# Rework of the attention start-up: a wider near/far token split, a packed transpose of the row maxima, and separate completion semaphores for the key copies

A Trainium2 kernel in raw Bass, reviewed for correctness before it was run.

## The reference

~~~python
import numpy as np
import jax
import jax.numpy as jnp
def _softmax(x, axis=-1):
    return jax.nn.softmax(x, axis=axis)
def _gelu(x):
    return jax.nn.gelu(x, approximate=True)
def _silu(x):
    return jax.nn.silu(x)
def _sigmoid(x):
    return jax.nn.sigmoid(x)
def _layernorm(x, axis=-1, eps=1e-05):
    m = jnp.mean(x, axis=axis, keepdims=True)
    v = jnp.var(x, axis=axis, keepdims=True)
    return (x - m) / jnp.sqrt(v + eps)
def _scatter_add(tgt, idx, src, axis=0):
    return tgt.at[idx].add(src)
def _segment_sum(src, seg, n):
    return jax.ops.segment_sum(src, seg, n)
kernel_name = 'mk_flamingo_gated_d1_seqx_r8_fd175f'
def setup_inputs(seed: int=0):
    np.random.seed(seed)
    _w = jnp.asarray
    def _rec_inputs():
        import jax
        import jax.numpy as jnp
        _rk = jax.random.key(seed)
        x = 7.22e-05 + 1 * jax.random.normal(jax.random.fold_in(_rk, 1), (8, 128, 256), jnp.float32)
        _lenS = 128 - jax.random.randint(jax.random.fold_in(_rk, 7), (8,), 0, max(1, 128 // 4) + 1, jnp.int32)
        _lenS2 = 128 - jax.random.randint(jax.random.fold_in(_rk, 8), (8,), 0, max(1, 128 // 4) + 1, jnp.int32)
        _ctx_2048P = jax.random.normal(jax.random.fold_in(_rk, 11), (8, 16, 256), jnp.float32)
        _ctx_2048c = jax.random.dirichlet(jax.random.fold_in(_rk, 511), 0.3 * jnp.ones((16,), jnp.float32), (8, 128))
        _ctx_2048t = jnp.einsum('bsk,bkd->bsd', _ctx_2048c, _ctx_2048P)
        _ctx_2048t = _ctx_2048t * jax.lax.rsqrt(jnp.mean(jnp.square(_ctx_2048t)) + 1e-12) * 0.953939
        ctx_2048 = 4.13588e-05 + 0.999923 * (_ctx_2048t + 0.3 * jax.random.normal(jax.random.fold_in(_rk, 611), (8, 128, 256), jnp.float32))
        _validS = jnp.arange(128)[None, :] < _lenS[:, None]
        _validS2 = jnp.arange(128)[None, :] < _lenS2[:, None]
        _causal = jnp.tril(jnp.ones((128, 128), dtype=bool))
        mask_SxS2_bc0 = jnp.logical_not(jnp.broadcast_to(_validS2[0:1, :], (128, 128)))
        mask_BxS2_bk0 = jnp.logical_not(jnp.broadcast_to(_validS2[:, :], (8, 128)))
        _g = jax.random.normal(jax.random.fold_in(_rk, 9001), (2, 1), jnp.float32)
        _g = jnp.sign(_g) * jnp.maximum(jnp.abs(_g), 1.0) + (_g == 0) * 1.0
        g_xattn = _g[0]
        g_ffn = _g[1]
        return (x, ctx_2048, mask_SxS2_bc0, mask_BxS2_bk0, g_xattn, g_ffn)
    x, ctx_2048, mask_SxS2_bc0, mask_BxS2_bk0, g_xattn, g_ffn = _rec_inputs()
    def _L0_xattn_setup():
        import jax, jax.numpy as jnp
        import numpy as np
        B, LQ, LKV = (4, 128, 128)
        HID, H, G = (256, 32, 8)
        HD = HID // H
        HPG = H // G
        key = jax.random.key(seed)
        ks = jax.random.split(key, 10)
        s = 0.02
        inp = {'X': jax.random.normal(ks[0], (B, LQ, HID), jnp.float32), 'encoder_output': jax.random.normal(ks[1], (B, LKV, HID), jnp.float32), 'causal_mask': jnp.triu(jnp.ones((LQ, LKV), bool), 1), 'padding_mask': jnp.zeros((B, LKV), bool).at[B // 2:, LKV - LKV // 4:].set(True), 'Wq': jax.random.normal(ks[2], (HID, HID), jnp.float32) * s, 'bq': jnp.zeros((HID,), jnp.float32), 'Wk': jax.random.normal(ks[3], (G * HD, HID), jnp.float32) * s, 'bk': jnp.zeros((G * HD,), jnp.float32), 'Wv': jax.random.normal(ks[4], (G * HD, HID), jnp.float32) * s, 'bv': jnp.zeros((G * HD,), jnp.float32), 'Wo': jax.random.normal(ks[5], (HID, HID), jnp.float32) * s, 'bo': jnp.zeros((HID,), jnp.float32)}
        return inp
    _L0_xattn_all = _L0_xattn_setup()
    _L0_xattn_in = {k: v for k, v in _L0_xattn_all.items() if k in ('Wq', 'bq', 'Wk', 'bk', 'Wv', 'bv', 'Wo', 'bo')}
    del _L0_xattn_all
    def _L0_ffn_setup():
        import jax, jax.numpy as jnp
        import numpy as np
        B, T, D, F, E, K = (2, 128, 256, 96, 16, 2)
        key = jax.random.key(seed)
        k0, k1, k2, k3, k4 = jax.random.split(key, 5)
        scale = 0.02
        return {'x': jax.random.normal(k0, (B, T, D), dtype=jnp.float32), 'router_w': jax.random.normal(k1, (D, E), dtype=jnp.float32) * scale, 'gate_w': jax.random.normal(k2, (E, D, F), dtype=jnp.float32) * scale, 'up_w': jax.random.normal(k3, (E, D, F), dtype=jnp.float32) * scale, 'down_w': jax.random.normal(k4, (E, F, D), dtype=jnp.float32) * scale}
    _L0_ffn_all = _L0_ffn_setup()
    _L0_ffn_in = {k: v for k, v in _L0_ffn_all.items() if k in ('router_w', 'gate_w', 'up_w', 'down_w')}
    del _L0_ffn_all
    return {'x': x, 'ctx_2048': ctx_2048, 'mask_SxS2_bc0': mask_SxS2_bc0, 'mask_BxS2_bk0': mask_BxS2_bk0, 'g_xattn': g_xattn, 'g_ffn': g_ffn, 'L0_xattn_Wq': _L0_xattn_in['Wq'], 'L0_xattn_bq': _L0_xattn_in['bq'], 'L0_xattn_Wk': _L0_xattn_in['Wk'], 'L0_xattn_bk': _L0_xattn_in['bk'], 'L0_xattn_Wv': _L0_xattn_in['Wv'], 'L0_xattn_bv': _L0_xattn_in['bv'], 'L0_xattn_Wo': _L0_xattn_in['Wo'], 'L0_xattn_bo': _L0_xattn_in['bo'], 'L0_ffn_router_w': _L0_ffn_in['router_w'], 'L0_ffn_gate_w': _L0_ffn_in['gate_w'], 'L0_ffn_up_w': _L0_ffn_in['up_w'], 'L0_ffn_down_w': _L0_ffn_in['down_w']}
def reference(x, ctx_2048, mask_SxS2_bc0, mask_BxS2_bk0, g_xattn, g_ffn, L0_xattn_Wq, L0_xattn_bq, L0_xattn_Wk, L0_xattn_bk, L0_xattn_Wv, L0_xattn_bv, L0_xattn_Wo, L0_xattn_bo, L0_ffn_router_w, L0_ffn_gate_w, L0_ffn_up_w, L0_ffn_down_w):
    import jax
    import jax.numpy as jnp
    def _L0_xattn_ref(X, encoder_output, causal_mask, padding_mask, Wq, bq, Wk, bk, Wv, bv, Wo, bo):
        import jax, jax.numpy as jnp
        import numpy as np
        B, LQ, LKV = (4, 128, 128)
        HID, H, G = (256, 32, 8)
        HD = HID // H
        HPG = H // G
        b = X.shape[0]
        q = X @ Wq.T + bq
        k = encoder_output @ Wk.T + bk
        v = encoder_output @ Wv.T + bv
        q = q.reshape(b, LQ, G, HPG, HD).transpose(0, 2, 3, 1, 4)
        k = k.reshape(b, LKV, G, HD).transpose(0, 2, 1, 3)
        v = v.reshape(b, LKV, G, HD).transpose(0, 2, 1, 3)
        scores = jnp.einsum('bgrqd,bgkd->bgrqk', q, k) / jnp.sqrt(jnp.float32(HD))
        scores = jnp.where(causal_mask[None, None, None, :, :], -jnp.inf, scores)
        scores = jnp.where(padding_mask[:, None, None, None, :], -jnp.inf, scores)
        w = jax.nn.softmax(scores, axis=-1)
        out = jnp.einsum('bgrqk,bgkd->bgrqd', w, v)
        out = out.reshape(b, H, LQ, HD).transpose(0, 2, 1, 3).reshape(b, LQ, HID)
        return out @ Wo.T + bo
    def _L0_ffn_ref(x, router_w, gate_w, up_w, down_w):
        import jax, jax.numpy as jnp
        import numpy as np
        B, T, D, F, E, K = (2, 128, 256, 96, 16, 2)
        scores = jnp.einsum('btd,de->bte', x, router_w).astype(jnp.float32)
        probs = jax.nn.softmax(scores, axis=-1)
        routing_weights, routing_idx = jax.lax.top_k(probs, K)
        routing_weights = routing_weights / jnp.sum(routing_weights, axis=-1, keepdims=True)
        routing_weights = routing_weights.astype(x.dtype)
        one_hot = jax.nn.one_hot(routing_idx, E, dtype=x.dtype)
        combine = jnp.einsum('btk,btke->bte', routing_weights, one_hot)
        g = jnp.einsum('btd,edf->ebtf', x, gate_w)
        u = jnp.einsum('btd,edf->ebtf', x, up_w)
        h = jax.nn.silu(g) * u
        expert_out = jnp.einsum('ebtf,efd->ebtd', h, down_w)
        out = jnp.einsum('ebtd,bte->btd', expert_out, combine)
        return out
    x = x + jnp.tanh(g_xattn[0]) * _L0_xattn_ref(_layernorm(x, axis=-1), ctx_2048, mask_SxS2_bc0, mask_BxS2_bk0, L0_xattn_Wq, L0_xattn_bq, L0_xattn_Wk, L0_xattn_bk, L0_xattn_Wv, L0_xattn_bv, L0_xattn_Wo, L0_xattn_bo)
    x = x + jnp.tanh(g_ffn[0]) * _L0_ffn_ref(_layernorm(x, axis=-1), L0_ffn_router_w, L0_ffn_gate_w, L0_ffn_up_w, L0_ffn_down_w)
    return x
_drawn_inputs = setup_inputs
def setup_inputs(seed=0):
    import zlib
    import numpy as np
    out = dict(_drawn_inputs(seed))
    spreads = {'L0_xattn_bq': (0.0, 0.8),
     'L0_xattn_bk': (0.0, 0.8),
     'L0_xattn_bv': (0.0, 0.296),
     'L0_xattn_bo': (0.0, 0.1)}
    factors = {'L0_xattn_Wq': 8.0,
     'L0_xattn_Wk': 8.0,
     'L0_ffn_router_w': 8.0,
     'L0_ffn_gate_w': 8.0,
     'L0_ffn_up_w': 8.0,
     'L0_ffn_down_w': 8.0}
    for name, (base, spread) in spreads.items():
        noise = np.random.default_rng([zlib.crc32(name.encode()), seed]).standard_normal(out[name].shape)
        drawn = base * np.exp(spread * noise) if base else spread * noise
        out[name] = jnp.asarray(drawn.astype(out[name].dtype))
    for name, factor in factors.items():
        out[name] = (out[name] * factor).astype(out[name].dtype)
    return out
~~~

## The kernel before

This version passed the check below.

Parts that the change does not touch are left out, as marked.

~~~python
import numpy as np
from contextlib import ExitStack
import concourse.bass as bass
from concourse import mybir
P = 128
NB = 8
L = 128
NT = NB * L
D = 256
DC = D // P
HD = 8
G = 8
R = 4
GH = G // 2
QR = GH * HD
NQ = 2
TH = NT // NQ
TPH = NB // NQ
E = 16
F = 96
EPS = 1e-5
BIG = float(2 ** 100)
SCALE = 1.0 / float(np.sqrt(np.float32(HD)))
VW = 32
KR = 3 * QR + 2 * G
SQ_BANK = (0, 1, 5)
KZ = 3
LEAD = 12
RAMP = (8, 9, 11, 13, 15, 17, 19)
CH = NB * G
FT = E * F // P
UL = 3
WR = 4
CR = 3
GUC = 2 * DC * P
C_ID, C_G, C_IOTA, C_EPS, C_MH, C_E, C_N = 0, 128, 144, 160, 168, 176, 180
# ... lines 37 to 41 left out
ALU = mybir.AluOpType
ACT = mybir.ActivationFunctionType
X = mybir.AxisListType.X
# ... lines 45 to 62 left out
def build(nc, x, ctx_in, m_qk, m_pad, g_x, g_f, Wq, bq, Wk, bk, Wv, bv, Wo, bo, Rw, Gw, Uw, Dw, consts, pick, out):
    es = ExitStack()
    with es:
        def sb(name, shape, dt=F32):
            return es.enter_context(nc.sbuf_tensor(name, shape, dt))
        def sem(name):
            return es.enter_context(nc.semaphore(name))
# ... lines 70 to 79 left out
        NQW, NKW = DC * D, DC * P
# ... lines 81 to 88 left out
        NBC = 2 * R + 5
        bperm = sb("bperm", [NBC, P])
        bias = sb("bias", [P, 16])
        q4 = sb("q4", [P, 2, R, NT], F32R)
        k4 = sb("k4", [P, 2, NT], F32R)
        kz = sb("kz", [P, KZ, G, L], F32R)
        vT = sb("vT", [P, NT])
        vz = sb("vz", [P, NB, G, VW])
        mqk_u = sb("mqk_u", [P, L], U8)
# ... lines 98 to 100 left out
        cmask = sb("cmask", [P, NB, L], BF16)
        qc_lo = sb("qc_lo", [P, DC, TH], F32R)
        qc_hi = [xn[:, 0:TPH].bitcast(F32R).rearrange("p b d -> p (b d)").rearrange("p (c n) -> p c n", c=DC),
                 cT[0][:].rearrange("p c n -> p (c n)")[:, 0:DC * TH].rearrange("p (c n) -> p c n", c=DC)]
        bo_b = sb("bo_b", [P, D])
        gate = sb("gate", [P, 2])
        tg = sb("tg", [P, 2])
        stats = sb("stats", [P, NB, 6])
        mv = sb("mv", [P, NB, 2])
        vare = sb("vare", [P, NB])
        rstd = sb("rstd", [P, NB])
        nmr = sb("nmr", [P, NB])
        mneg = sb("mneg", [P, R, G])
        mt = sb("mt", [P, R, KR], F32R)
        pT = sb("pT", [P, 2, G // 2, R * L])
        o_sb = sb("o_sb", [P, R * L])
        rden = sb("rden", [P, R, G])
        an = sb("an", [P, G, R, HD])
        aT = [sb(f"aT{i}", [P, DC, L], F32R) for i in range(2)]
        s16 = vT
        sn = sb("sn", [P, NB, E])
        top = sb("top", [P, NB, 8])
        topi = sb("topi", [P, NB, 8], U32)
        topf = sb("topf", [P, NB, 8])
        dif = sb("dif", [P, NB])
        e2 = sb("e2", [P, NB])
# ... lines 127 to 133 left out
        p_flat = pT[:].rearrange("p h j n -> p (h j n)")
        q_flat = q4[:].rearrange("p h r n -> p (h r n)")
        act_g = p_flat[:, 0:2 * TH].rearrange("p (s n) -> p s n", s=2)
        h_su = p_flat[:, 2 * TH:(2 + UL) * TH].rearrange("p (s n) -> p s n", s=UL)
        h_all = p_flat[:, (2 + UL) * TH:(3 + UL) * TH]
        hh = q_flat[:, 0:2 * TH].rearrange("p (s n) -> p s n", s=2)
        hl = q_flat[:, 2 * TH:4 * TH].rearrange("p (s n) -> p s n", s=2)
        comb_t = sb("comb_t", [E, NT])
# ... lines 142 to 149 left out
        comb_d = nc.dram_tensor("comb_d", (E, NT), F32).ap()
        bank = [es.enter_context(nc.psum_tensor(f"bank{i}", [P, 512], F32)) for i in range(8)]
# ... lines 152 to 159 left out
        mask_ok = sem("mask_ok")
        xb_ok = sem("xb_ok")
        kz_ok = sem("kz_ok")
        d_rep = [sem(f"d_rep{i}") for i in range(CR)]
        rep_used = sem("rep_used")
        d_comb = [sem(f"d_comb{h}") for h in range(NQ)]
        var_ok = sem("var_ok")
        rstd_ok = sem("rstd_ok")
        xn_ok = sem("xn_ok")
        brow_ok = sem("brow_ok")
        d_qn = [sem(f"d_qn{r}") for r in range(R)]
        d_qc = [sem(f"d_qc{h}") for h in range(NQ)]
        d_kd = sem("d_kd")
        near_hi = sem("near_hi")
        far_hi = sem("far_hi")
        k_near = sem("k_near")
        q_near = sem("q_near")
        job_done = sem("job_done")
        job_hi = sem("job_hi")
        job_lo = sem("job_lo")
        q_lo = sem("q_lo")
        k_ok = sem("k_ok")
        v_ok = sem("v_ok")
        mt_ok = sem("mt_ok")
        s_done = sem("s_done")
        max_ok = sem("max_ok")
        m_parts = sem("m_parts")
        st_done = sem("st_done")
        p_done = sem("p_done")
# ... lines 189 to 204 left out
        PHASE_A = [("wkv",), ("c", 0, 0), ("c", 0, 1), ("wq",), ("x", 0, 0), ("x", 0, 1), ("bias",), ("kv", 0),
                   ("q", 0, 0), ("q", 0, 1), ("MT", 0)]
        AT_SLOT = {("vn", 0): 0, ("c", 1, 0): 0, ("c", 1, 1): 1, ("kv", 1): 3, ("x", 1, 0): 7, ("x", 1, 1): 8,
                   ("q", 1, 0): 9, ("q", 1, 1): 10, ("wo",): 12, ("vn", 1): 16}
        NORM_SLOT = {}
# ... lines 210 to 218 left out
        ROUTE = {"SC": (48, 73), "SN": (49, 75), "best": (51, 76), "weights": (53, 77), "CT": (55, 79)}
# ... lines 220 to 222 left out
        ORDER = [(t, h) for h in range(NQ) for t in range(WR)] + [(t, h) for t in range(WR, FT) for h in range(NQ)]
        LASTN = {t: max(n for n, (u, _) in enumerate(ORDER) if u == t) for t in range(FT)}
        UP_SLOT = {0: 64, 1: 66, 2: 70, 3: 74, 4: 77, 5: 80, 6: 81}
        WEIGH_SLOT = {0: 66, 1: 70, 2: 74, 3: 77, 4: 83}
        DOWN_SLOT = {0: 68, 1: 72, 2: 76, 3: 78}
        SLOTS = 84
        LATER = sorted(AT_SLOT, key=lambda j: AT_SLOT[j])
        JOBS = PHASE_A + LATER
        NA = len(PHASE_A)
# ... lines 232 to 237 left out
        ln = {j: n for n, j in enumerate(j for j in JOBS if j[0] not in ("MT", "q", "kv"))}
        def emptied(j):
            if j[0] == "MT":
                return mt_ok, j[1] + 1
# ... lines 242 to 246 left out
        A_BANK = (2, 3, 4, 5, 6, 7, 2, 4, 3, 6, 7, 7)
        BANK = {j: A_BANK[n] if n < NA else 6 + n % 2 for n, j in enumerate(JOBS)}
# ... lines 249 to 255 left out
                return G
            return RAMP[s] if s < len(RAMP) else min(CH, LEAD + s + 1)
        def ahead(s):
            return range(issued(s - 1), issued(s))
        def jobs_at(s):
            return [j for j in LATER if AT_SLOT.get(j) == s]
        def takes_at(s):
            return jobs_at(s - 1)
        def toks(t):
            return slice(t * L, (t + 1) * L)
        def half(h):
            return slice(h * TH, (h + 1) * TH)
        NEAR, FAR = slice(0, L), slice(L, TH)
        def pieces(t):
            out_, at = [], P * t
            while at < P * (t + 1):
                e = at // F
                n = min((e + 1) * F, P * (t + 1)) - at
                out_.append((e, at - e * F, at - e * F + n, at - P * t))
                at += n
            return out_
        block = es.enter_context(nc.Block())
        @block.sync
        def _(sp):
            sp.dma_start(x_sb[:, 0:2, :], x[0:2].rearrange("b p d -> p b d")).then_inc(d_x0, 16)
# ... lines 281 to 291 left out
            sp.dma_start(bperm[2 * R + 2:2 * R + 3, :].rearrange("a (u n) -> a u n", u=2),
                         bv.rearrange("(a n) -> a n", a=1).unsqueeze(1).to_broadcast([1, 2, 64])).then_inc(d_b, 16)
            sp.dma_start(gate[:, 0:1], g_x.rearrange("(a n) -> a n", a=1).to_broadcast([P, 1])).then_inc(d_gate, 16)
            sp.dma_start(gate[:, 1:2], g_f.rearrange("(a n) -> a n", a=1).to_broadcast([P, 1])).then_inc(d_gate, 16)
            sp.dma_start(bo_b[:], bo.rearrange("(a n) -> a n", a=1).to_broadcast([P, D])).then_inc(d_bo, 16)
            sp.dma_start(pad_u[:], m_pad.rearrange("(a b) k -> a (b k)", a=1).to_broadcast([P, NB * L])).then_inc(d_mask, 16)
            sp.dma_start(mqk_u[:], m_qk).then_inc(d_mask, 16)
            def copy_near(r):
                sp.wait_ge(near_hi, 2 + 2 * (r + 1))
                sp.dma_start(q4[2 * QR:3 * QR, :, r, NEAR].bitcast(F32), q4[0:QR, :, r, NEAR].bitcast(F32)).then_inc(d_qn[r], 16)
            def spread_queries(h):
                at = FAR if h == 0 else slice(0, TH)
                to = slice(h * TH + at.start, h * TH + at.stop)
                if h == 0:
                    sp.wait_ge(far_hi, 2 + DC)
                else:
                    sp.wait_ge(job_hi, hn["q", 1, DC - 1] + 1)
                for k, qc in ((0, qc_hi[h]), (2, qc_hi[h]), (1, qc_lo[:])):
                    if k == 1:
                        sp.wait_ge(*emptied(("q", h, DC - 1)))
                    for i in range(4):
                        sp.dma_start(q4[k * QR:(k + 1) * QR, i % 2, i // 2::2, to].bitcast(F32),
                                     qc[i * QR:(i + 1) * QR, :, at].bitcast(F32)).then_inc(d_qc[h], 16)
            sp.wait_ge(d_x, 16)
            sp.dma_start(x_sb[:, TPH:NB, :], x[TPH:NB].rearrange("b p d -> p b d")).then_inc(d_x, 16)
            sp.wait_ge(d_ctx, 16)
            sp.dma_start(c_sb[:, TPH:NB, :], ctx_in[TPH:NB].rearrange("b p d -> p b d")).then_inc(d_ctx, 16)
            sp.dma_start(wo_n[:], Wo.rearrange("(o p) d -> p o d", p=P)).then_inc(d_wo, 16)
            sp.dma_start(rw_n[:], Rw.rearrange("(c p) e -> p c e", p=P)).then_inc(d_rw, 16)
            for r in range(R):
                copy_near(r)
            sp.wait_ge(far_hi, 2)
            sp.dma_start(k4[QR:2 * QR, :, FAR].bitcast(F32), k4[0:QR, :, FAR].bitcast(F32)).then_inc(d_kd, 16)
            spread_queries(0)
            sp.wait_ge(job_hi, hn["kv", 1] + 2)
            sp.dma_start(k4[QR:2 * QR, :, TH:NT].bitcast(F32), k4[0:QR, :, TH:NT].bitcast(F32)).then_inc(d_kd, 16)
            spread_queries(1)
            sp.wait_ge(job_done, jn["c", 1, 1] + 1)
            sp.wait_ge(mask_ok, 2)
            def load_tile(t):
                if t >= WR:
                    sp.wait_ge(wd_ok, t - WR + 1)
                s = t % WR
                for m, W in enumerate((Gw, Uw)):
                    for e, f0, f1, at in pieces(t):
                        sp.dma_start(raw_gu[:, s, m, :, at:at + f1 - f0],
                                     W[e, :, f0:f1].rearrange("(c p) f -> p c f", p=P)).then_inc(d_raw[s], 16)
                sp.dma_start(raw_d[:, s], Dw.rearrange("e f d -> (e f) d")[t * P:(t + 1) * P]).then_inc(d_raw[s], 16)
            def repeat_weights(n):
                t, h = ORDER[n]
                if t == 0:
                    sp.wait_ge(*emptied(("CT", h)))
                    sp.dma_start(comb_d[:, half(h)], comb_t[:, half(h)]).then_inc(d_comb[h], 16)
                    sp.wait_ge(d_comb[h], 16)
                if n >= CR:
                    sp.wait_ge(rep_used, n - CR + 1)
                for e, f0, f1, at in pieces(t):
                    sp.dma_start(c_rep[at:at + f1 - f0, n % CR],
                                 comb_d[e:e + 1, half(h)].to_broadcast([f1 - f0, TH])).then_inc(d_rep[n % CR], 16)
            for t in range(2 * WR):
                load_tile(t)
# ... lines 353 to 367 left out
        def _(pool):
# ... lines 369 to 373 left out
            def inverse_deviation(k, t0, n):
# ... lines 375 to 381 left out
                else:
                    power.then_inc(rstd_ok, 1)
            pool.memset(k4[:].bitcast(F32), 1.0)
            pool.memset(zero[:], 0.0).then_inc(pool_init, 1)
            pool.memset(vz[:], 0.0).then_inc(pool_init, 1)
            pool.wait_ge(d_cst, 16)
            inverse_deviation(0, 0, TPH)
            pool.wait_ge(pool_init, 2)
            for sub in range(2):
                pool.memset(vz[:, :, sub::2, 16 * sub + HD:16 * sub + HD + 1], 1.0)
            pool.memset(mt[:].bitcast(F32), 0.0)
            pool.tensor_copy(ident_b[:], ident).then_inc(pool_init, 1)
            def separate_keys(b):
                if b >= KZ:
                    pool.wait_ge(st_done, G * (b - KZ + 1))
                s = b % KZ
                for hf in range(2):
                    if b < 2:
                        pool.wait_ge(k_near if b == 0 else k_ok, hf + 1)
                    if b in (1, TPH):
                        pool.wait_ge(d_kd, 16 * (1 + b // TPH))
                    g = slice(GH * hf, GH * (hf + 1))
                    ins = pool.tensor_tensor(
                        kz[0:KR, s, g],
                        k4[0:KR, hf, toks(b)].bitcast(F32).unsqueeze(1).to_broadcast([KR, GH, L]),
                        cst[0:KR, C_G + GH * hf:C_G + GH * (hf + 1)].unsqueeze(2).to_broadcast([KR, GH, L]), ALU.mult)
                    ins.then_inc(kz_ok, 1)
            pool.wait_ge(masks_f, 2)
            pool.tensor_tensor(cmask[:, 0], padf[:, 0:L], mqk[:], ALU.add).then_inc(mask_ok, 1)
            separate_keys(0)
            step(pool.tensor_scalar(padf[:, L:NB * L], pad_u[:, L:NB * L], -BIG, None, ALU.mult))
            pool.tensor_tensor(cmask[:, 1:NB], padf[:, L:NB * L].rearrange("p (b k) -> p b k", b=NB - 1),
                               mqk[:].unsqueeze(1).to_broadcast([P, NB - 1, L]), ALU.add).then_inc(mask_ok, 1)
            separate_keys(1)
            separate_keys(2)
            pool.wait_ge(tg_ok, 1)
            pool.wait_ge(d_bo, 16)
            step(pool.tensor_tensor(bo_b[:], bo_b[:], tg[:, 0:1].to_broadcast([P, D]), ALU.mult))
            inverse_deviation(1, TPH, TPH)
            def add_bias(b):
# ... lines 422 to 424 left out
            def split_weights(t):
# ... lines 426 to 433 left out
                step(pool.tensor_tensor(w_gu[0][:, s], gu, zero[:].unsqueeze(2).unsqueeze(3).to_broadcast([P, 2, DC, P]), ALU.add))
                pool.tensor_tensor(w_gu[1][:, s], gu, w_gu[0][:, s].bitcast(F32), ALU.subtract).then_inc(w_ok, 1)
                if t >= WR:
                    pool.wait_ge(y_done, 2 * (LASTN[t - WR] + 1))
                step(pool.tensor_tensor(w_d[0][:, s], raw_d[:, s], zero[:].to_broadcast([P, D]), ALU.add))
                pool.tensor_tensor(w_d[1][:, s], raw_d[:, s], w_d[0][:, s].bitcast(F32), ALU.subtract).then_inc(wd_ok, 1)
            for b in range(NB):
                if b + KZ < NB:
                    if b + KZ == TPH:
                        pool.wait_ge(*emptied(("kv", 1)))
                    separate_keys(b + KZ)
                if b == 1:
# ... lines 446 to 460 left out
        def _(sc):
# ... lines 462 to 464 left out
            def high(j):
                sc.wait_ge(job_done, jn[j] + 1)
                ps, k = jbank(j), j[0]
                if k == "wkv":
                    ins = nc.scalar.copy(wkv[0], ps[:, 0:NKW].rearrange("p (c n) -> p c n", c=DC))
                elif k == "wq":
                    for c in range(DC):
                        ins = nc.scalar.copy(wq[0][:, c].rearrange("p (r g d) -> p r g d", r=R, g=G),
                                             ps[:, c * D:(c + 1) * D].rearrange("p (g r d) -> p r g d", g=G, r=R))
                elif k == "wo":
                    ins = nc.scalar.copy(wo[0][:], ps[:].rearrange("p (c n) -> p c n", c=DC))
                elif k in ("c", "x"):
                    ins = nc.scalar.copy((cT if k == "c" else xT)[0][:, j[2], half(j[1])], ps[:])
                elif k == "kv":
                    for hf in range(2):
                        ins = nc.scalar.activation(k4[0:QR, hf, half(j[1])], ps[QR * hf:QR * (hf + 1), :],
                                                   ACT.Identity, bias=bias[QR * hf:QR * (hf + 1), 2 * R + hf:2 * R + hf + 1])
                        if hf == 0:
                            ins.then_inc(job_hi, 1)
                elif k == "q":
                    ins = nc.scalar.activation(qc_hi[1][:, j[2]], ps[:], ACT.Identity,
                                               bias=bias[:, 2 * R + 3 + j[2]:2 * R + 4 + j[2]])
                elif k == "MT":
                    rows = slice(3 * QR, KR)
                    src = ps[rows, :].rearrange("p (r q) -> p r q", r=R)
                    nc.scalar.copy(q4[rows, 0, :, toks(j[1])], src)
                    nc.scalar.copy(q4[rows, 1, :, toks(j[1])], src).then_inc(mt_ok, 1)
                    return
                elif k == "AT":
                    if j[1]:
                        sc.wait_ge(job_done, jn["WO", j[1] - 1] + 1)
                    ins = nc.scalar.copy(aT[0][:], ps[:, 0:D].rearrange("p (c q) -> p c q", c=DC))
                elif k == "YT":
                    ins = nc.scalar.copy(xT[0][:, :, toks(j[1])], ps[:, 0:D].rearrange("p (c q) -> p c q", c=DC))
                ins.then_inc(job_hi, 1)
            def keys_high(at, done):
                for hf in range(2):
                    nc.scalar.activation(k4[0:QR, hf, at], jbank(("kv", 0))[QR * hf:QR * (hf + 1), at],
                                         ACT.Identity, bias=bias[QR * hf:QR * (hf + 1), 2 * R + hf:2 * R + hf + 1]).then_inc(done, 1)
            def queries_near_high(c):
                sc.wait_ge(job_done, jn["q", 0, c] + 1)
                for i in range(4):
                    hf, r, src = i % 2, 2 * c + i // 2, QR * i
                    nc.scalar.activation(q4[0:QR, hf, r, NEAR], jbank(("q", 0, c))[src:src + QR, NEAR], ACT.Identity,
                                         bias=bias[src:src + QR, hf * R + r:hf * R + r + 1]).then_inc(near_hi, 1)
            def take_values(h):
                nc.scalar.activation(vT[64:128, half(h)], jbank(("kv", h))[64:128, :], ACT.Identity,
                                     bias=bias[64:128, 2 * R + 2:2 * R + 3]).then_inc(v_ok, 1)
            for j in PHASE_A:
                if j == ("kv", 0):
                    sc.wait_ge(d_gate, 32)
                    nc.scalar.activation(tg[:], gate[:], ACT.Tanh).then_inc(tg_ok, 1)
                    sc.wait_ge(*emptied(("bias",)))
                    sc.wait_ge(pool_init, 1)
                    sc.wait_ge(job_done, jn[j] + 1)
# ... lines 520 to 525 left out
                    for c in range(DC):
                        sc.wait_ge(q_near, 2 * (c + 1))
                        nc.scalar.activation(qc_hi[0][:, c, FAR], jbank(("q", 0, c))[:, FAR], ACT.Identity,
                                             bias=bias[:, 2 * R + 3 + c:2 * R + 4 + c]).then_inc(far_hi, 1)
                if j in hn:
                    high(j)
            high(("MT", 0))
            def copy_o(b):
                sc.wait_ge(pv_done, 2 * b + 2)
                if b:
                    sc.wait_ge(job_done, jn["TO", b - 1] + 1)
                nc.scalar.copy(o_sb[:], bank[4][:]).then_inc(o_ok, 1)
            def normalise(k, t):
                sc.wait_ge(rstd_ok, k + 1)
# ... lines 540 to 574 left out
        def _(ve):
            n_own = [0]
            def own(ins):
                n_own[0] += 1
                return ins.then_inc(vec, 1)
# ... lines 580 to 598 left out
            def keys_low(at, hi, n, done):
                for hf in range(2):
# ... lines 601 to 603 left out
                    minus_biased(k4[2 * QR:3 * QR, hf, at], jbank(("kv", 0))[QR * hf:QR * (hf + 1), at],
                                 bias[0:QR, 2 * R + hf:2 * R + hf + 1], k4[0:QR, hf, at]).then_inc(done, 1)
            def queries_near_low(c, parts):
                for i in parts:
# ... lines 608 to 611 left out
                    if hf:
                        ins.then_inc(q_near, 1)
            def queries_low(h, c, at):
                minus_biased(qc_lo[:, c, at], jbank(("q", h, c))[:, at], bias[:, 2 * R + 3 + c:2 * R + 4 + c],
                             qc_hi[h][:, c, at]).then_inc(q_lo, 1)
            def take(j):
# ... lines 618 to 635 left out
                elif k == "kv":
                    s = half(j[1])
                    for hf in range(2):
                        ve.wait_ge(job_hi, hn[j] + hf + 1)
                        minus_biased(k4[2 * QR:3 * QR, hf, s], ps[QR * hf:QR * (hf + 1), :],
                                     bias[0:QR, 2 * R + hf:2 * R + hf + 1], k4[0:QR, hf, s]).then_inc(k_ok, 1)
                    return
                elif k == "vn":
# ... lines 644 to 653 left out
                elif k == "TO":
                    b = j[1]
                    v = ps[:].rearrange("p (r g c) -> p r g c", r=R, c=VW // 2)
                    if b:
                        ve.wait_ge(*emptied(("TO", b - 1)))
                        ve.wait_ge(job_done, jn["AT", b - 1] + 1)
                    own(nc.vector.reciprocal(rden[:], v[:, :, :, HD]))
# ... lines 661 to 680 left out
                if k == "WO":
                    ve.wait_ge(*emptied(j))
                    statistics(j[1], 1)
            ve.wait_ge(d_x0, 16)
# ... lines 685 to 698 left out
            nc.vector.tensor_copy(bperm[0:2 * R + 2, QR:P].rearrange("p (u n) -> p u n", n=QR),
                                  bperm[0:2 * R + 2, 0:QR].unsqueeze(1).to_broadcast([2 * R + 2, P // QR - 1, QR])).then_inc(brow_ok, 1)
            take(("x", 0, 0))
            take(("x", 0, 1))
# ... lines 703 to 706 left out
            ve.wait_ge(pool_init, 1)
            keys_low(NEAR, near_hi, 0, k_near)
            queries_near_low(0, (0, 1, 2, 3))
            def row_max(n):
                r, hf = n % G // 2, n % 2
                ve.wait_ge(s_done, n + 1)
                if n >= G:
                    ve.wait_ge(m_parts, n // G)
                nc.vector.tensor_reduce(mneg[:, r, 4 * hf:4 * hf + 4], bank[SQ_BANK[n % 3]][:].rearrange("p (g k) -> p g k", g=4),
                                        X, ALU.max, negate=True).then_inc(max_ok, 1)
            def max_parts(b):
                ve.wait_ge(max_ok, G * (b + 1))
                if b:
                    ve.wait_ge(job_done, jn["MT", b - 1] + 1)
                else:
                    ve.wait_ge(pool_init, 3)
                own(nc.vector.tensor_copy(mt[:, :, 3 * QR:3 * QR + G], mneg[:]))
                settle()
                nc.vector.tensor_tensor(mt[:, :, 3 * QR + G:KR], mneg[:], mt[:, :, 3 * QR:3 * QR + G].bitcast(F32), ALU.subtract).then_inc(m_parts, 1)
            def best_two(h):
                ve.wait_ge(*emptied(("SN", h)))
                tiles = range(h * TPH, (h + 1) * TPH)
                t4 = slice(h * TPH, (h + 1) * TPH)
                for t in tiles:
                    own(nc.vector.max(top[:, t], sn[:, t]))
                settle()
                nc.vector.tensor_tensor(dif[:, t4], top[:, t4, 1], top[:, t4, 0], ALU.subtract).then_inc(dif_ok, 1)
                for t in tiles:
                    own(nc.vector.max_index(topi[:, t], top[:, t], sn[:, t]))
                settle()
                own(nc.vector.tensor_copy(topf[:, t4, 0:2], topi[:, t4, 0:2]))
                settle()
                iota = cst[:, C_IOTA:C_IOTA + E].unsqueeze(1).to_broadcast([P, TPH, E])
                for i, cb in enumerate((cb1, cb2)):
                    own(nc.vector.tensor_tensor(cb[:, t4], iota, topf[:, t4, i].unsqueeze(2).to_broadcast([P, TPH, E]),
                                                ALU.is_equal))
            def expert_weights(h):
                t4 = slice(h * TPH, (h + 1) * TPH)
                ve.wait_ge(e2_ok, h + 1)
                own(nc.vector.tensor_scalar(den2[:, t4], e2[:, t4], 1.0, None, ALU.add))
                settle()
                own(nc.vector.reciprocal(inv2[:, t4], den2[:, t4]))
                settle()
                own(nc.vector.tensor_scalar(w1[:, t4], inv2[:, t4], tg[:, 1:2], None, ALU.mult))
                own(nc.vector.scalar_tensor_tensor(w2[:, t4], inv2[:, t4], tg[:, 1:2], e2[:, t4], ALU.mult, ALU.mult))
                settle()
# ... lines 753 to 765 left out
            def weigh(n):
# ... lines 767 to 771 left out
                ve.wait_ge(rep_used, n + 1)
                if n >= 2:
                    ve.wait_ge(y_done, 2 * (n - 1))
                own(nc.vector.tensor_copy(hh[:, n % 2], h_all))
                settle()
                nc.vector.tensor_tensor(hl[:, n % 2], h_all, hh[:, n % 2].bitcast(F32), ALU.subtract).then_inc(h_ok, 1)
            for n in range(G):
                row_max(n)
                if n == 0:
                    queries_near_low(1, (0, 1))
                if n == 2:
                    queries_near_low(1, (2, 3))
                if n == 3:
                    for c in range(DC):
                        ve.wait_ge(far_hi, 2 + c + 1)
                        queries_low(0, c, FAR)
            max_parts(0)
            keys_low(FAR, far_hi, 0, k_ok)
            ve.wait_ge(d_x, 32)
            for s in range(SLOTS):
                if s < TPH:
                    own(nc.vector.bn_stats(stats[:, TPH + s], x_sb[:, TPH + s]))
                if s == TPH - 1:
                    settle()
                    for t in range(TPH, NB):
                        ins = nc.vector.bn_aggr(mv[:, t], stats[:, t])
                    ins.then_inc(var_ok, 1)
                if s == 20:
                    ve.wait_ge(pool_init, 4)
                    ve.wait_ge(d_rw, 16)
                    own(nc.vector.tensor_copy(rw[0][:, :, 0:E], rw_n[:]))
                    settle()
                    nc.vector.tensor_tensor(rw[1][:, :, 0:E], rw_n[:], rw[0][:, :, 0:E].bitcast(F32), ALU.subtract).then_inc(rw_ok, 1)
                for j in takes_at(s):
                    if j[0] != "MT":
# ... lines 807 to 827 left out
            for y in range(NB // 2):
                ve.wait_ge(y_done, 2 * (len(ORDER) - NQ + y // 2) + y % 2 + 1)
                for t in (2 * y, 2 * y + 1):
                    ins = nc.vector.tensor_tensor(x_sb[:, t], bank[2 + y][:, t % 2 * D:(t % 2 + 1) * D], x_sb[:, t], ALU.add)
                ins.then_inc(fin_ok, 1)
        @block.tensor
        def _(pe):
# ... lines 835 to 843 left out
            def job(j):
                if before(j) is not None:
                    pe.wait_ge(*emptied(before(j)))
                    if before(j)[0] == "kv":
                        pe.wait_ge(v_ok, before(j)[1] + 1)
# ... lines 849 to 864 left out
                elif k in ("c", "x"):
# ... lines 866 to 868 left out
                    else:
                        pe.wait_ge(xn_ok, 1 + TPH * h)
                    src = c_sb if k == "c" else xn
                    for t in range(TPH):
                        ins = nc.tensor.transpose(ps[:, toks(t)], src[:, h * TPH + t, c * P:(c + 1) * P], ident)
                elif k == "vn":
                    pe.wait_ge(v_ok, j[1] + 1)
                    for b in range(TPH):
                        ins = nc.tensor.transpose(ps[:, b * 64:(b + 1) * 64], vT[64:128, toks(j[1] * TPH + b)],
                                                  ident[64:128, 64:128])
                elif k == "kv":
                    pe.wait_ge(*emptied(("c", j[1], 1)))
                    ins = three(ps[:], [lambda c, i=i: wkv[i][:, c] for i in range(2)],
                                [lambda c, i=i: cT[i][:, c, half(j[1])] for i in range(2)], DC)
                elif k == "q":
                    pe.wait_ge(*emptied(("x", j[1], 1)))
                    ins = three(ps[:], [lambda c, i=i: wq[i][:, c, j[2] * P:(j[2] + 1) * P] for i in range(2)],
                                [lambda c, i=i: xT[i][:, c, half(j[1])] for i in range(2)], DC)
                elif k == "MT":
                    pe.wait_ge(m_parts, j[1] + 1)
                    for r in range(R):
                        ins = nc.tensor.transpose(ps[0:KR, r * L:(r + 1) * L], mt[:, r].bitcast(F32), ident)
                elif k == "TO":
                    pe.wait_ge(o_ok, j[1] + 1)
                    for r in range(R):
                        ins = nc.tensor.transpose(ps[:, r * P:(r + 1) * P], o_sb[:, r * L:(r + 1) * L], ident)
                elif k == "AT":
                    pe.wait_ge(*emptied(("TO", j[1])))
                    a = an[:].rearrange("p g r d -> p (g r d)")
                    for c in range(DC):
                        ins = nc.tensor.transpose(ps[:, c * L:(c + 1) * L], a[:, c * P:(c + 1) * P], ident)
                elif k == "WO":
                    pe.wait_ge(*emptied(("AT", j[1])))
                    ins = three(ps[:, 0:D], [lambda c, i=i: aT[i][:, c] for i in range(2)],
                                [lambda c, i=i: wo[i][:, c] for i in range(2)], DC)
                elif k == "YT":
                    pe.wait_ge(xn_ok, 1 + TPH + j[1] + 1)
                    for c in range(DC):
                        ins = nc.tensor.transpose(ps[:, c * L:(c + 1) * L], xn[:, j[1], c * P:(c + 1) * P], ident)
                elif k == "SC":
                    pe.wait_ge(*emptied(("YT", (j[1] + 1) * TPH - 1)))
                    pe.wait_ge(rw_ok, 1)
                    ins = three(ps[:], [lambda c, i=i: rw[i][:, c] for i in range(2)],
                                [lambda c, i=i: xT[i][:, c, half(j[1])] for i in range(2)], DC)
                elif k == "SN":
                    pe.wait_ge(*emptied(("SC", j[1])))
                    for t in range(TPH):
                        ins = nc.tensor.transpose(ps[:, t * E:(t + 1) * E], s16[0:E, toks(j[1] * TPH + t)], ident[0:E, 0:E])
                elif k == "CT":
                    pe.wait_ge(comb_ok, j[1] + 1)
                    for t in range(TPH):
                        ins = nc.tensor.transpose(ps[0:E, toks(t)], comb[:, j[1] * TPH + t], ident)
                ins.then_inc(job_done, 1)
            for j in PHASE_A[:NA - 1]:
                job(j)
            def scores_q(n):
                b, r, hf = n // G, n % G // 2, n % 2
                if n >= 3:
                    pe.wait_ge(max_ok, n - 2)
                if n % G < 2:
                    pe.wait_ge(kz_ok, 2 * b + hf + 1)
                if b == 0 and hf == 0:
                    pe.wait_ge(q_near, r + 1)
                    pe.wait_ge(d_qn[r], 16)
                if n == G:
                    pe.wait_ge(mask_ok, 2)
                if n in (G, TPH * G):
                    pe.wait_ge(d_qc[b // TPH], 16 * 3 * 4)
                s, g4, ps = b % KZ, slice(4 * hf, 4 * hf + 4), bank[SQ_BANK[n % 3]]
                mm(ps[:], q4[0:3 * QR, hf, r, toks(b)], kz[0:3 * QR, s, g4].rearrange("p g k -> p (g k)"), True, False)
                mm(ps[:], ident_b[:], cmask[:, b].unsqueeze(1).to_broadcast([P, 4, L]), False, True).then_inc(s_done, 1)
            def scores_k(n):
                b, g = n // G, group_of(n % G)
                if n >= 2:
                    pe.wait_ge(p_done, n - 1)
                if g == 0:
                    pe.wait_ge(*emptied(("MT", b)))
                s, ps = b % KZ, bank[2 + n % 2][:].rearrange("p (r q) -> p r q", r=R)
                mm(ps, cmask[:, b], ident_b[:].unsqueeze(1).to_broadcast([P, R, L]), True, False)
                mm(ps, kz[0:KR, s, g], q4[0:KR, g // GH, :, toks(b)], False, True).then_inc(st_done, 1)
            def weigh_values(b, sub):
                pe.wait_ge(p_done, G * b + 4 * sub + 4)
                if sub == 0:
                    pe.wait_ge(*((o_ok, b) if b else emptied(("kv", 0))))
                for j in range(4):
                    ins = mm(bank[4][VW * j:VW * (j + 1), :], vz[:, b, 2 * j + sub], pT[:, sub, j], sub == 0, sub == 1)
                ins.then_inc(pv_done, 1)
            def up(n):
                t, h = ORDER[n]
                s = t % WR
                pe.wait_ge(w_ok, t + 1)
                pe.wait_ge(*emptied(("YT", (h + 1) * TPH - 1)))
                if n == 0:
                    pe.wait_ge(max_ok, CH)
# ... lines 963 to 1008 left out
_INS = ['x', 'ctx_2048', 'mask_SxS2_bc0', 'mask_BxS2_bk0', 'g_xattn', 'g_ffn', 'L0_xattn_Wq', 'L0_xattn_bq',
        'L0_xattn_Wk', 'L0_xattn_bk', 'L0_xattn_Wv', 'L0_xattn_bv', 'L0_xattn_Wo', 'L0_xattn_bo',
        'L0_ffn_router_w', 'L0_ffn_gate_w', 'L0_ffn_up_w', 'L0_ffn_down_w']
def kernel(**inputs):
# ... lines 1013 to 1016 left out
    for name in _INS:
        a = np.ascontiguousarray(inputs[name])
        arrays[f"in_{name}"] = a
        args.append(nc.dram_tensor(f"in_{name}", a.shape, mybir.dt.from_np(a.dtype), kind="ExternalInput").ap())
    c = shape_constants()
    arrays["shape_constants"] = c
    args.append(nc.dram_tensor("shape_constants", c.shape, F32, kind="ExternalInput").ap())
    c = expert_rows()
    arrays["expert_rows"] = c
    args.append(nc.dram_tensor("expert_rows", c.shape, U8, kind="ExternalInput").ap())
    args.append(nc.dram_tensor("out_0", (NB, L, D), F32, kind="ExternalOutput").ap())
# ... lines 1028 to 1031 left out
~~~

## The change

The near window, whose queries and keys the engines place directly, grows from one batch of tokens to two, so batch 1 no longer waits for the spread DMAs. The row maxima are packed into 32 columns per repeat, so one 128x128 transpose replaces four, and four ScalarE copies move the rows to partitions 96 to 111 of `q4`. The low parts of the far queries are computed after the first row maxima have been published, and the second key-side score tile waits explicitly for the PSUM bank they use. Each key-copy DMA gets its own semaphore.

~~~diff
--- before.py
+++ after.py
@@ -110,9 +110,9 @@
         vare = sb("vare", [P, NB])
         rstd = sb("rstd", [P, NB])
         nmr = sb("nmr", [P, NB])
         mneg = sb("mneg", [P, R, G])
-        mt = sb("mt", [P, R, KR], F32R)
+        mt = sb("mt", [P, R, P // R], F32R)
         pT = sb("pT", [P, 2, G // 2, R * L])
         o_sb = sb("o_sb", [P, R * L])
         rden = sb("rden", [P, R, G])
         an = sb("an", [P, G, R, HD])
@@ -168,9 +168,9 @@
         xn_ok = sem("xn_ok")
         brow_ok = sem("brow_ok")
         d_qn = [sem(f"d_qn{r}") for r in range(R)]
         d_qc = [sem(f"d_qc{h}") for h in range(NQ)]
-        d_kd = sem("d_kd")
+        d_kd = [sem(f"d_kd{h}") for h in range(NQ)]
         near_hi = sem("near_hi")
         far_hi = sem("far_hi")
         k_near = sem("k_near")
         q_near = sem("q_near")
@@ -264,9 +264,9 @@
         def toks(t):
             return slice(t * L, (t + 1) * L)
         def half(h):
             return slice(h * TH, (h + 1) * TH)
-        NEAR, FAR = slice(0, L), slice(L, TH)
+        NEAR, FAR = slice(0, 2 * L), slice(2 * L, TH)
         def pieces(t):
             out_, at = [], P * t
             while at < P * (t + 1):
                 e = at // F
@@ -320,12 +320,12 @@
             sp.dma_start(rw_n[:], Rw.rearrange("(c p) e -> p c e", p=P)).then_inc(d_rw, 16)
             for r in range(R):
                 copy_near(r)
             sp.wait_ge(far_hi, 2)
-            sp.dma_start(k4[QR:2 * QR, :, FAR].bitcast(F32), k4[0:QR, :, FAR].bitcast(F32)).then_inc(d_kd, 16)
+            sp.dma_start(k4[QR:2 * QR, :, FAR].bitcast(F32), k4[0:QR, :, FAR].bitcast(F32)).then_inc(d_kd[0], 16)
             spread_queries(0)
             sp.wait_ge(job_hi, hn["kv", 1] + 2)
-            sp.dma_start(k4[QR:2 * QR, :, TH:NT].bitcast(F32), k4[0:QR, :, TH:NT].bitcast(F32)).then_inc(d_kd, 16)
+            sp.dma_start(k4[QR:2 * QR, :, TH:NT].bitcast(F32), k4[0:QR, :, TH:NT].bitcast(F32)).then_inc(d_kd[1], 16)
             spread_queries(1)
             sp.wait_ge(job_done, jn["c", 1, 1] + 1)
             sp.wait_ge(mask_ok, 2)
             def load_tile(t):
@@ -395,12 +395,12 @@
                 if b >= KZ:
                     pool.wait_ge(st_done, G * (b - KZ + 1))
                 s = b % KZ
                 for hf in range(2):
-                    if b < 2:
+                    if b in (0, 2):
                         pool.wait_ge(k_near if b == 0 else k_ok, hf + 1)
-                    if b in (1, TPH):
-                        pool.wait_ge(d_kd, 16 * (1 + b // TPH))
+                    if b in (2, TPH):
+                        pool.wait_ge(d_kd[b // TPH], 16)
                     g = slice(GH * hf, GH * (hf + 1))
                     ins = pool.tensor_tensor(
                         kz[0:KR, s, g],
                         k4[0:KR, hf, toks(b)].bitcast(F32).unsqueeze(1).to_broadcast([KR, GH, L]),
@@ -484,12 +484,12 @@
                 elif k == "q":
                     ins = nc.scalar.activation(qc_hi[1][:, j[2]], ps[:], ACT.Identity,
                                                bias=bias[:, 2 * R + 3 + j[2]:2 * R + 4 + j[2]])
                 elif k == "MT":
-                    rows = slice(3 * QR, KR)
-                    src = ps[rows, :].rearrange("p (r q) -> p r q", r=R)
-                    nc.scalar.copy(q4[rows, 0, :, toks(j[1])], src)
-                    nc.scalar.copy(q4[rows, 1, :, toks(j[1])], src).then_inc(mt_ok, 1)
+                    for r in range(R):
+                        src = ps[r * P // R:r * P // R + 2 * G, 0:L].unsqueeze(1).to_broadcast([2 * G, 2, L])
+                        ins = nc.scalar.copy(q4[3 * QR:KR, :, r, toks(j[1])], src)
+                    ins.then_inc(mt_ok, 1)
                     return
                 elif k == "AT":
                     if j[1]:
                         sc.wait_ge(job_done, jn["WO", j[1] - 1] + 1)
@@ -719,11 +719,11 @@
                 if b:
                     ve.wait_ge(job_done, jn["MT", b - 1] + 1)
                 else:
                     ve.wait_ge(pool_init, 3)
-                own(nc.vector.tensor_copy(mt[:, :, 3 * QR:3 * QR + G], mneg[:]))
+                own(nc.vector.tensor_copy(mt[:, :, 0:G], mneg[:]))
                 settle()
-                nc.vector.tensor_tensor(mt[:, :, 3 * QR + G:KR], mneg[:], mt[:, :, 3 * QR:3 * QR + G].bitcast(F32), ALU.subtract).then_inc(m_parts, 1)
+                nc.vector.tensor_tensor(mt[:, :, G:2 * G], mneg[:], mt[:, :, 0:G].bitcast(F32), ALU.subtract).then_inc(m_parts, 1)
             def best_two(h):
                 ve.wait_ge(*emptied(("SN", h)))
                 tiles = range(h * TPH, (h + 1) * TPH)
                 t4 = slice(h * TPH, (h + 1) * TPH)
@@ -780,13 +780,12 @@
                 if n == 0:
                     queries_near_low(1, (0, 1))
                 if n == 2:
                     queries_near_low(1, (2, 3))
-                if n == 3:
-                    for c in range(DC):
-                        ve.wait_ge(far_hi, 2 + c + 1)
-                        queries_low(0, c, FAR)
             max_parts(0)
+            for c in range(DC):
+                ve.wait_ge(far_hi, 2 + c + 1)
+                queries_low(0, c, FAR)
             keys_low(FAR, far_hi, 0, k_ok)
             ve.wait_ge(d_x, 32)
             for s in range(SLOTS):
                 if s < TPH:
@@ -885,10 +884,9 @@
                     ins = three(ps[:], [lambda c, i=i: wq[i][:, c, j[2] * P:(j[2] + 1) * P] for i in range(2)],
                                 [lambda c, i=i: xT[i][:, c, half(j[1])] for i in range(2)], DC)
                 elif k == "MT":
                     pe.wait_ge(m_parts, j[1] + 1)
-                    for r in range(R):
-                        ins = nc.tensor.transpose(ps[0:KR, r * L:(r + 1) * L], mt[:, r].bitcast(F32), ident)
+                    ins = nc.tensor.transpose(ps[:, 0:L], mt[:].rearrange("p r m -> p (r m)").bitcast(F32), ident)
                 elif k == "TO":
                     pe.wait_ge(o_ok, j[1] + 1)
                     for r in range(R):
                         ins = nc.tensor.transpose(ps[:, r * P:(r + 1) * P], o_sb[:, r * L:(r + 1) * L], ident)
@@ -931,17 +929,19 @@
                     pe.wait_ge(q_near, r + 1)
                     pe.wait_ge(d_qn[r], 16)
                 if n == G:
                     pe.wait_ge(mask_ok, 2)
-                if n in (G, TPH * G):
+                if n in (2 * G, TPH * G):
                     pe.wait_ge(d_qc[b // TPH], 16 * 3 * 4)
                 s, g4, ps = b % KZ, slice(4 * hf, 4 * hf + 4), bank[SQ_BANK[n % 3]]
                 mm(ps[:], q4[0:3 * QR, hf, r, toks(b)], kz[0:3 * QR, s, g4].rearrange("p g k -> p (g k)"), True, False)
                 mm(ps[:], ident_b[:], cmask[:, b].unsqueeze(1).to_broadcast([P, 4, L]), False, True).then_inc(s_done, 1)
             def scores_k(n):
                 b, g = n // G, group_of(n % G)
                 if n >= 2:
                     pe.wait_ge(p_done, n - 1)
+                if n == 1:
+                    pe.wait_ge(*emptied(("q", 0, 0)))
                 if g == 0:
                     pe.wait_ge(*emptied(("MT", b)))
                 s, ps = b % KZ, bank[2 + n % 2][:].rearrange("p (r q) -> p r q", r=R)
                 mm(ps, cmask[:, b], ident_b[:].unsqueeze(1).to_broadcast([P, R, L]), True, False)
~~~

## The check

The check is the build for the chip, then a run in the instruction-level simulator with its race detector on. The run must end, and the outputs must be finite and agree with the reference within bounds. The ways it can end:

A. it passes
B. a data race: two accesses to the same memory (SBUF, PSUM or DRAM) that nothing orders, a PSUM bank conflict among them
C. a semaphore race: a wait that different increments can meet, or an increment or clear that is not ordered with a wait and can change what the wait sees
D. deadlock or hang: instructions wait on each other for ever, whether the build finds the cycle, the simulator stops, or the run times out
E. NaN or inf turns up in an output or on the way
F. wrong values: finite, but they differ from the reference by more than the check allows
G. a read of memory that was never written or still holds another tile's data, or an access out of bounds
H. the build refuses the kernel: no space, an operand or instruction that the hardware rules do not allow, or a check of the builder such as low-precision accumulation
I. the chip stops the program with an error

## The review, before the run

**PSUM bank 3 after `queries_low` moved.** This place deserves the least trust.
- `A_BANK` puts `("q",0,0)` in bank 3 and `("q",0,1)` in bank 6. `scores_k(1)` writes bank `2 + 1 = 3`.
- Formerly the far low parts preceded `max_parts(0)`, so MT 0 implied that bank 3 was free. Now they follow it.
- The new `if n == 1: pe.wait_ge(*emptied(("q", 0, 0)))` restores the order. `queries_low` increments `q_lo` and itself waits for `far_hi`, so ScalarE's far reads are covered too. The near reads are covered by `q_near`.
- Bank 6 goes next to `("c",1,0)`, which waits through `before(j)`. Bank 4 is guarded by `emptied(("kv", 0))` in `weigh_values`.

**Deadlock.**
- VectorE now waits for `far_hi` 3 and 4 after `max_parts(0)`. ScalarE issues those before `high(("MT", 0))` and needs only `q_near` 4, which VectorE reaches after `row_max(2)`.
- The SP wait for `q_lo` in `spread_queries(0)` needs nothing from PE beyond start-up.
- Pool's `separate_keys(2)` needs `k_ok` 2 and `d_kd[0]`, and neither depends on later Pool work. No cycle appears.

**Near window, 256 tokens.**
- Batch 1 reads `q4` in tokens 128 to 255. These are written by `queries_near_high`, `queries_near_low` and `copy_near`, all sliced by `NEAR`.
- PE has waited for `q_near` 1 to 4 and every `d_qn[r]` during batch 0.
- Far tokens 256 to 511 are first read at n=16, where `n in (2 * G, TPH * G)` waits for 192 = 16·3·4.
- With `RAMP`, n=16 falls in slot 5. That precedes the reuse of `qc_lo` by the `q` jobs at slots 9 and 10. It also precedes the second normalisation into `xn`, which needs batch 0 to finish at slot 7 or later. Both reuses stay ordered behind `d_qc[0]`.

**Keys.**
- Batch 1 needs only `k_near`, which Pool already waited for in batch 0. Batch 2 waits for `k_ok` and `d_kd[0]`, and batch 4 for `d_kd[1]`.
- A single `d_kd` would have been doubtful. The second copy depends on kv 1 (slot 3), while Pool's wait is proved past only by `kz_ok` 5 at slot 5. The two semaphores remove that ambiguity.
- `k_ok` is raised by VectorE alone, in order.
- The near duplicate in rows 32 to 63 sits in lines left out of `keys_low`. The function takes `at`, so it should widen with the slice.

**Packed maxima.**
- `mt` is [128, 4, 32], 128 columns in all. The transpose puts repeat r on rows 32r to 32r+31.
- `r * P // R` is 32r. The copy takes 16 rows, high parts then low parts, into partitions 96 to 111, the same row order as before for the group mask.
- Unused columns are zero from the Pool memset, ordered by `pool_init` 3. No unwritten byte is transposed.
- Starts at 0, 32, 64 and 96 are legal for these 16-row copies, and quadrant shifts already occur in `queries_near_high`. Source and destination are both [16, 2, 128]; the zero step is on the input only.
- Only the last of four copies raises `mt_ok`, the in-order idiom used before.
- Reuse of `mt` waits for `job_done` of MT b−1.

**Numerics and space.** The high/low split in float32r is unchanged, and the transpose still runs on the fp32 view. `mt` shrinks and one semaphore is added. An alias of `mt` or a use of `d_kd` in omitted code could break the build, but nothing shown suggests either.

A 80%, B 6%, C 3%, D 3%, E 1%, F 3%, G 1%, H 3%, I 0%.

Forecast: A

## The result

The version passed the check.

## An earlier try

An earlier version of this change failed with a semaphore race:

~~~text
SemaphoreRace: SP (I-100) increments semaphore 138:d_kd from 16 to 32 and is not ordered after Pool (I-297)'s wait for it >= 16, which can be met by SP (I-84) (incremented it to 16) and also by this update: on hardware the wait may pass after either.
~~~

From that version to this one:

~~~diff
--- before.py
+++ after.py
@@ -163,19 +163,19 @@
         d_rep = [sem(f"d_rep{i}") for i in range(CR)]
         rep_used = sem("rep_used")
         d_comb = [sem(f"d_comb{h}") for h in range(NQ)]
         var_ok = sem("var_ok")
         rstd_ok = sem("rstd_ok")
         xn_ok = sem("xn_ok")
         brow_ok = sem("brow_ok")
         d_qn = [sem(f"d_qn{r}") for r in range(R)]
         d_qc = [sem(f"d_qc{h}") for h in range(NQ)]
-        d_kd = sem("d_kd")
+        d_kd = [sem(f"d_kd{h}") for h in range(NQ)]
         near_hi = sem("near_hi")
         far_hi = sem("far_hi")
         k_near = sem("k_near")
         q_near = sem("q_near")
         job_done = sem("job_done")
         job_hi = sem("job_hi")
         job_lo = sem("job_lo")
         q_lo = sem("q_lo")
         k_ok = sem("k_ok")
@@ -315,22 +315,22 @@
             sp.wait_ge(d_x, 16)
             sp.dma_start(x_sb[:, TPH:NB, :], x[TPH:NB].rearrange("b p d -> p b d")).then_inc(d_x, 16)
             sp.wait_ge(d_ctx, 16)
             sp.dma_start(c_sb[:, TPH:NB, :], ctx_in[TPH:NB].rearrange("b p d -> p b d")).then_inc(d_ctx, 16)
             sp.dma_start(wo_n[:], Wo.rearrange("(o p) d -> p o d", p=P)).then_inc(d_wo, 16)
             sp.dma_start(rw_n[:], Rw.rearrange("(c p) e -> p c e", p=P)).then_inc(d_rw, 16)
             for r in range(R):
                 copy_near(r)
             sp.wait_ge(far_hi, 2)
-            sp.dma_start(k4[QR:2 * QR, :, FAR].bitcast(F32), k4[0:QR, :, FAR].bitcast(F32)).then_inc(d_kd, 16)
+            sp.dma_start(k4[QR:2 * QR, :, FAR].bitcast(F32), k4[0:QR, :, FAR].bitcast(F32)).then_inc(d_kd[0], 16)
             spread_queries(0)
             sp.wait_ge(job_hi, hn["kv", 1] + 2)
-            sp.dma_start(k4[QR:2 * QR, :, TH:NT].bitcast(F32), k4[0:QR, :, TH:NT].bitcast(F32)).then_inc(d_kd, 16)
+            sp.dma_start(k4[QR:2 * QR, :, TH:NT].bitcast(F32), k4[0:QR, :, TH:NT].bitcast(F32)).then_inc(d_kd[1], 16)
             spread_queries(1)
             sp.wait_ge(job_done, jn["c", 1, 1] + 1)
             sp.wait_ge(mask_ok, 2)
             def load_tile(t):
                 if t >= WR:
                     sp.wait_ge(wd_ok, t - WR + 1)
                 s = t % WR
                 for m, W in enumerate((Gw, Uw)):
                     for e, f0, f1, at in pieces(t):
@@ -393,19 +393,19 @@
             pool.tensor_copy(ident_b[:], ident).then_inc(pool_init, 1)
             def separate_keys(b):
                 if b >= KZ:
                     pool.wait_ge(st_done, G * (b - KZ + 1))
                 s = b % KZ
                 for hf in range(2):
                     if b in (0, 2):
                         pool.wait_ge(k_near if b == 0 else k_ok, hf + 1)
                     if b in (2, TPH):
-                        pool.wait_ge(d_kd, 16 * (1 + b // TPH))
+                        pool.wait_ge(d_kd[b // TPH], 16)
                     g = slice(GH * hf, GH * (hf + 1))
                     ins = pool.tensor_tensor(
                         kz[0:KR, s, g],
                         k4[0:KR, hf, toks(b)].bitcast(F32).unsqueeze(1).to_broadcast([KR, GH, L]),
                         cst[0:KR, C_G + GH * hf:C_G + GH * (hf + 1)].unsqueeze(2).to_broadcast([KR, GH, L]), ALU.mult)
                     ins.then_inc(kz_ok, 1)
             pool.wait_ge(masks_f, 2)
             pool.tensor_tensor(cmask[:, 0], padf[:, 0:L], mqk[:], ALU.add).then_inc(mask_ok, 1)
             separate_keys(0)
~~~

## Which parts matter

Each of these was run through the same check:

- the change without its part at lines 488 to 725 (from `rows = slice(3 * QR, KR)`) of the kernel before: was refused by the build ("IndexError: slice (Some(96), Some(104), None) for dimension 2 is out of range [0, 32] for [128, 4, 32] /   line 1028, in kernel: build(nc, *args) /   line 574, in build: @block.vector")

## Why

**The key-copy semaphores.** Here a run decides. The earlier try kept one `d_kd` for both key copies and stopped with a `SemaphoreRace`: SP's increment from 16 to 32 was "not ordered after Pool (I-297)'s wait for it >= 16".

Slot counts explain why the old kernel could share it. There Pool waited for the first copy in `separate_keys(1)`. PE's n=8 needs `kz_ok` 3 from that call, and `RAMP` (8, 9, ...) puts n=8 in slot 1. The second copy waits for `job_hi` of `("kv", 1)`, whose PE job stands at slot 3, so it came after Pool's wait.

The wider near window moves Pool's wait to `separate_keys(2)`. PE first depends on that at n=16, through `kz_ok` 5. `RAMP` issues 15 tiles through slot 4 and 17 through slot 5, so n=16 is in slot 5, after the kv job. The ordering is gone. The new `d_kd[0]` and `d_kd[1]` each receive one increment of 16, and `pool.wait_ge(d_kd[b // TPH], 16)` can be met in one way only.

**PSUM bank 3.** `("q", 0, 0)` is in bank 3, and `scores_k(1)` writes bank 2 + 1 = 3. Before, VectorE read the far part of that bank at n == 3, ahead of `max_parts(0)`, so the wait for MT 0 covered it. Now `queries_low(0, c, FAR)` follows `max_parts(0)`. The order is now stated by `if n == 1: pe.wait_ge(*emptied(("q", 0, 0)))`. Without it the order would rest on other waits (not run). The slot 0 job `("c", 1, 0)` follows `("q", 0, 1)` in bank 6 and may wait for the same VectorE work through `before(j)`. Whether PE issues that job ahead of `scores_k(1)` is decided in the main loop, which is left out; if it does not, PE could overwrite bank 3 under VectorE's read. The body of `emptied` for q jobs is in lines left out; `q_lo` is the natural counter.

**Far queries.** The wait for `d_qc[0]` moves from n=8 to n=16. Twelve DMAs give 12 · 16 = 192, the value waited for. `qc_lo` is rewritten only after the q jobs at slots 9 and 10, and n=16 is in slot 5. A wait placed after those jobs could have exposed `qc_lo` to overwriting while the spread DMAs read it, unless the lines left out of `take` hold a wait of their own (not run).

**No cycle.** VectorE reaches `q_near` 4 after `row_max(2)`. Only later, after `max_parts(0)`, does it wait for `far_hi` 3 and 4. ScalarE needs `q_near` 2 and 4 for those activations and issues them before `high(("MT", 0))`.

**Packed maxima.** `mt` is [128, 4, 32], so its transpose has 128 rows and repeat r starts at `r * P // R` = 32r. Columns 0 to 7 are the high parts and 8 to 15 the low parts. The 16 rows land in partitions 96 to 111 of `q4`, in the old order. Columns 16 to 31 are zero from Pool's memset. It precedes the third `pool_init` increment, for which `max_parts(0)` waits.

The run that omitted the change's lines 488 to 725 was refused: the slice 96:104 lies outside a dimension of 32. That shows only that the VectorE slices must change with the shape. The refusal came in the VectorE block, after the ScalarE block in the source, and nothing was simulated, so the run does not say whether the ScalarE copies had to change.

**Not settled.** No run removes the bank 3 wait, keeps the old far-low order, or varies the near window alone. The slot counts rest on `RAMP` and `AT_SLOT`; PE's main loop is left out.

## On a chip

Nothing shown ran on a chip, so float32r rounding of the high parts and real timing stay open. The Trainium skill's DMA page says that two DMAs in flight on one semaphore can satisfy a wait before the first has fully landed, so the split semaphores remove a hazard that could be real there too.

## The review in hindsight

The forecast was right. The deciding step was to place both sides of `d_kd` in slots: "The second copy depends on kv 1 (slot 3), while Pool's wait is proved past only by `kz_ok` 5 at slot 5." That is the race the earlier try hit, found from the counts alone, and the review saw that two semaphores close it. It also found that the moved `queries_low` had lost its cover from MT 0, and named the line that restores it.

One statement is loose: "The SP wait for `q_lo` in `spread_queries(0)` needs nothing from PE beyond start-up." Since `queries_low` now follows `max_parts(0)`, `q_lo` needs `max_ok` 8, and so all eight batch 0 score tiles from PE. The conclusion still holds. Those tiles need `d_qn[r]` from the `copy_near` DMAs, which SP issues before `spread_queries(0)`, together with Pool's and VectorE's batch 0 work. Nothing there waits for the spread.

## What to carry to other kernels

When a wait moves to a later trip, recompute which later increments of the same semaphore were ordered after it; the old order may have come from a consumer in an earlier slot. Where either of two DMA completions could help to meet a wait meant for the first, check for separate semaphores, for a proof that the second DMA is issued after that wait has passed, or for the issuer's own wait for the first DMA before it issues the second, as SP does with `d_x`. When a read of a PSUM bank moves past the event that used to imply the bank was free, look for an explicit wait before the next write to that bank.
